# A change to a kernel

A Trainium2 kernel in raw Bass. Each change is traced through the code before it is run; then its result is given, and at the end why.

## The inputs

From the reference program:

~~~python
kernel_name = 'mk_vit_tower_d2_tok_img1024_r4_e45bf7'
~~~

The reference program's inputs, by name, type and shape:

~~~text
x: float32 [32, 3, 96, 96]
L0_tok_W_lin: float32 [256, 768]
L0_tok_b_lin: float32 [256]
L0_tok_class_token: float32 [1, 1, 256]
L0_tok_position_embeddings: float32 [1, 37, 256]
L0_attn_wq: float32 [16, 64, 256]
L0_attn_wk: float32 [16, 64, 256]
L0_attn_wv: float32 [16, 64, 256]
L0_attn_wo: float32 [256, 1024]
L0_ffn_w1: float32 [256, 1024]
L0_ffn_b1: float32 [1024]
L0_ffn_w2: float32 [1024, 256]
L0_ffn_b2: float32 [256]
L1_attn_Wq: float32 [256, 1024]
L1_attn_Wk: float32 [256, 1024]
L1_attn_Wv: float32 [256, 1024]
L1_attn_Wo: float32 [1024, 256]
L1_attn_bo: float32 [256]
L1_ffn_gate_weight: float32 [8, 256]
L1_ffn_w1: float32 [8, 1024, 256]
L1_ffn_b1: float32 [8, 1024]
L1_ffn_w2: float32 [8, 256, 1024]
L1_ffn_b2: float32 [8, 256]
~~~

## The kernel

This version passes the check below. Parts that the changes do not touch are left out, as marked.

~~~python
from contextlib import ExitStack
import concourse.bass as bass
from concourse import mybir
F32 = mybir.dt.float32
F32R = mybir.dt.float32r
BF16 = mybir.dt.bfloat16
I32 = mybir.dt.int32
ALU = mybir.AluOpType
ACT = mybir.ActivationFunctionType
AX_X = mybir.AxisListType.X
P = 128
B, C, IMG, PATCH = 32, 3, 96, 16
SIDE = IMG // PATCH
TOK = SIDE * SIDE + 1
D = 256
KD = D // P
KF = C * PATCH * PATCH // P
HEADS, DH = 16, 64
HD = HEADS * DH
KO = HD // P
FF = 1024
KH = FF // P
E = 8
TOPK = 4 * 256 * 6
NLOG = B * TOK * E
GI = 3
GW = GI * TOK + 1
NG = -(-B // GI)
NTOK = [min(GI, B - g * GI) * TOK for g in range(NG)]
T = (NG - 1) * GW + NTOK[-1]
GC = 3
CW = GC * GW
NC = -(-NG // GC)
CHUNKS = [(c * CW, min(CW, T - c * CW)) for c in range(NC)]
GROUPS = [list(range(c * GC, min((c + 1) * GC, NG))) for c in range(NC)]
QH = 4
NQ = HEADS // QH
QUADS = [(c, g, t) for c in range(NC) for g in GROUPS[c] for t in range(NQ)]
EPS = 1e-5
UNIT = 256.0
MAGIC = 1.5 * 2.0 ** 23
KNOT = 64.0
MAGIC_KNOT = MAGIC * KNOT
# ... lines 44 to 51 left out
S_B2M = S_B1M + E * KH
S_GATE = S_B2M + KD * E
S_END = S_GATE + KD * E
PIECE = KD * 1024
WSLOTS = 4
def vit_tower(nc, x, w_lin, weights, small, ident_in, mask_in, out):
    with ExitStack() as ctx:
        def sb(name, shape, dt=F32):
            return ctx.enter_context(nc.sbuf_tensor(name, shape, dt))
        def sem(name):
            return ctx.enter_context(nc.semaphore(name))
        h = sb("h", [P, KD, T])
        xn = sb("xn", [P, 2, KD, T], F32R)
        wslot = sb("wslot", [P, WSLOTS, 2, PIECE], F32R)
        raw = sb("raw", [P, 2, PIECE])
        hid = sb("hid", [P, 2, 2, KH * CW], F32R)
        work = sb("work", [P, HEADS, CW])
        vbuf = sb("vbuf", [P, 2, HD])
        probs = sb("probs", [P, 3, QH * GW])
        probsT = sb("probsT", [P, 2, QH * GW])
        xc = sb("xc", [P, 2, KD, CW])
        sq = sb("sq", [P, KD, CW])
        rs = sb("rs", [P, CW])
        rt = sb("rt", [P, CW])
        prm = sb("prm", [P, S_END])
# ... lines 77 to 79 left out
        gateR = sb("gateR", [P, 2, KD * E], F32R)
        ident = sb("ident", [P, P])
        identb = sb("identb", [P, P], BF16)
        maskf = sb("maskf", [P, 2, GW])
# ... lines 84 to 91 stand in the diff
        rsum = sb("rsum", [P, 4 * QH])
        logits = sb("logits", [P, NG * E])
        keys = sb("keys", [P, NG * E])
# ... lines 95 to 100 left out
        found = sb("found", [P, 1], I32)
        tryb = sb("tryb", [P, 1], I32)
        newb = sb("newb", [P, 1], I32)
        bank = {n: ctx.enter_context(nc.psum_tensor(n, [P, 512], F32))
                for n in ("D0", "D1", "S0", "S1", "T0", "T1", "O0", "O1")}
        BD = [bank["D0"], bank["D1"]]
        BS = [bank["S0"], bank["S1"]]
        BT = [bank["T0"], bank["T1"]]
        BO = [bank["O0"], bank["O1"]]
        BH = BD + BS
        small_in = sem("small_in")
        mats_in = sem("mats_in")
# ... lines 113 to 119 stand in the diff
        pool_line = sem("pool_line")
        consts = sem("consts")
        params = sem("params")
        masks = sem("masks")
        emb_mm = sem("emb_mm")
        h_set = sem("h_set")
        pads = sem("pads")
        ln_mean = [sem(f"ln_mean{n}") for n in range(4)]
        ln_xc = [sem(f"ln_xc{n}") for n in range(4)]
        ln_sq = [sem(f"ln_sq{n}") for n in range(4)]
        ln_var = [sem(f"ln_var{n}") for n in range(4)]
        ln_ln = [sem(f"ln_ln{n}") for n in range(4)]
        ln_rs = [sem(f"ln_rs{n}") for n in range(4)]
# ... lines 133 to 139 stand in the diff
        s_mm = [sem(f"s_mm{n}") for n in range(2)]
# ... lines 141 to 149 left out
        h_attn = [sem(f"h_attn{n}") for n in range(2)]
        ff1_mm = sem("ff1_mm")
        ff_t = sem("ff_t")
# ... lines 153 to 155 left out
        ff_knot = sem("ff_knot")
        ff_y0 = sem("ff_y0")
        ff_y1 = sem("ff_y1")
# ... lines 159 to 164 stand in the diff
        ff2_mm = sem("ff2_mm")
        ff2_ev = sem("ff2_ev")
        h_ff = sem("h_ff")
        log_mm = sem("log_mm")
# ... lines 169 to 172 left out
        gb_act = sem("gb_act")
# ... lines 174 to 177 left out
        m2_mm = sem("m2_mm")
        m_y = sem("m_y")
        h_moe = sem("h_moe")
        stored = sem("stored")
        FIRST_W = 1 + NC
        NSTART = FIRST_W + 2
        NPIECE = FIRST_W + len(weights)
        def piece_split(i):
            return (start_split, i + 1) if i < NSTART else (pool_split, i - NSTART + 1)
# ... lines 187 to 195 left out
        def place_free(i):
            if i < FIRST_W:
                return (emb_mm, KD * (i - 2)) if i >= 3 else None
            j = i - FIRST_W
            if j < WSLOTS - 1:
                return None
            return [(emb_mm, KD * NC),
                    (qk_mm[0], 16 * (NC - 1) + 8), (qk_mm[0], 16 * NC), (v_mm[0], 2 * NG), (out_mm[0], KD * NC),
                    (ff1_mm, KH * NC), (ff2_mm, KD * NC),
                    (qk_mm[1], 16 * (NC - 1) + 8), (qk_mm[1], 16 * NC), (v_mm[1], 2 * NG), (out_mm[1], KD * NC),
                    ][j - 3] if j < 14 else ((m1_mm, m2_mm)[j % 2], (KH, KD)[j % 2] * NC * ((j - 14) // 2 + 1))
        W_QKVO = [0, 6]
        W_FF, W_MOE = 4, 10
# ... lines 209 to 214 left out
        def cols(g):
            return slice(g * GW, g * GW + NTOK[g])
        def ff_bufs(s):
            w = CHUNKS[s // KH][1]
            return [work[:, 5 * (s % 3) + k, 0:w] for k in range(5)]
        def ff_pool_diff(pool, s):
# ... lines 221 to 226 stand in the diff
            nc.gpsimd.tensor_tensor(y0, y0, v, ALU.add).then_inc(ff_sum, 1)
        def moe_add(pool, e, c, dc):
            a, w = CHUNKS[c]
            j = (e * NC + c) * KD + dc
            pool.wait_ge(m_y, j + 1)
            if j >= KD * NC:
# ... lines 233 to 238 stand in the diff
            return work[:, 4 + j % 4, :]
        def moe_gate(e, c):
            return work[:, 8 + (e % 2) * NC + c, :]
        def heads_out(k, c, t, a, nt):
            m = QH * (t // 2)
# ... lines 244 to 249 stand in the diff
            sp.dma_start(prm[:, :], small).then_inc(small_in, 16)
            for i in range(NPIECE):
                if i >= 2:
                    sp.wait_ge(*piece_split(i - 2))
# ... lines 254 to 268 left out
            for c, (a, w) in enumerate(CHUNKS):
                sp.wait_ge(h_moe, KD * NC * (E - 1) + KD * (c + 1))
                sp.dma_start(out[:, :, a:a + w], h[:, :, a:a + w]).then_inc(stored, 16)
            sp.wait_ge(stored, 16 * NC)
        @block.gpsimd
# ... lines 274 to 326 stand in the diff
                        pe.wait_ge(h_set, KD * (c - 1) + dc + 1)
                    wl = [wslot[:, WSLOTS - 1, k, 0:KF * D].rearrange("p (a n) -> p a n", n=D) for k in range(2)]
                    split_products(pe, BD[dc][:, 0:w],
# ... lines 330 to 358 stand in the diff
                    a, w = CHUNKS[c]
                    pe.wait_ge(ln_out[n], c + 1)
                    for m in range(2 * KO):
                        j = 2 * KO * c + m
# ... lines 363 to 383 stand in the diff
                                       lambda i: normed(i, cols(g)),
                                       lambda i: [weight(v_w, k, HD)[:, i, half * 512:(half + 1) * 512]
                                                  for k in range(2)], KD, v_mm[l])
                def scores(q):
# ... lines 388 to 395 stand in the diff
                    pe.matmul(bank4, identb[0:nt, 0:nt], maskb[0:nt, l, :, 0:nt], start=True, stop=False,
                              skip_group_check=True)
                    r = DH * (t % 2)
                    for i, hd in enumerate(heads(t)):
                        mm = pe.matmul(BS[q % 2][0:nt, i * GW:i * GW + nt],
                                       work[r:r + DH, hd // 2, a:a + nt], work[r:r + DH, KO + hd // 2, a:a + nt],
                                       start=False, stop=(i == QH - 1), skip_group_check=True)
                    mm.then_inc(s_mm[l], 1)
                def transposes(q):
# ... lines 405 to 410 stand in the diff
                        mm = pe.transpose(BT[q % 2][0:nt, i * GW:i * GW + nt],
                                          probs[0:nt, q % 3, i * GW:i * GW + nt], ident[0:nt, 0:nt])
                    mm.then_inc(t_mm[l], 1)
# ... lines 414 to 439 left out
                for c in range(NC):
                    project_qk(c)
                    mine = [q for q in range(len(QUADS)) if QUADS[q][0] == c]
                    for q in mine + [mine[-1] + 1, mine[-1] + 2, mine[-1] + 3]:
# ... lines 444 to 448 left out
                            transposes(q - 2)
# ... lines 450 to 459 stand in the diff
                if c == 0:
                    wait_weight(pe, W_FF)
                for m in range(KH):
# ... lines 463 to 471 stand in the diff
                if c == 0:
                    wait_weight(pe, W_FF + 1)
                for dc in range(KD):
                    if c >= 1:
                        pe.wait_ge(ff2_ev, KD * (c - 1) + dc + 1)
# ... lines 477 to 497 stand in the diff
                          stop=True).then_inc(cnt_mm, 1)
            def moe_up(e, c):
                a, w = CHUNKS[c]
                if c == 0:
                    wait_weight(pe, W_MOE + 2 * e)
                for m in range(KH):
                    s = (e * NC + c) * KH + m
                    if s >= 4:
                        pe.wait_ge(m_gelu, s - 3)
# ... lines 507 to 515 stand in the diff
                    if j >= 2:
                        pe.wait_ge(gb_act, j - 1)
# ... lines 518 to 524 left out
            def moe_down(e, c):
# ... lines 526 to 530 left out
                for dc in range(KD):
                    if j >= 1:
                        pe.wait_ge(m_y, KD * (j - 1) + dc + 1)
# ... lines 534 to 544 stand in the diff
                    spread_gates(e)
                if n >= 1:
                    moe_down(*steps[n - 1])
            moe_down(*steps[-1])
        @block.scalar
        def _(act):
            done = [0]
            def link(ins):
                done[0] += 1
                ins.then_inc(act_line, 1)
                act.wait_ge(act_line, done[0])
            def high_part(i):
                act.wait_ge(raw_in[i % 2], 16 * (i // 2 + 1))
                if place_free(i):
                    act.wait_ge(*place_free(i))
                nc.scalar.activation(piece_place(i)[0], raw[:, i % 2, 0:piece_size(i)],
                                     ACT.Copy).then_inc(high_ready, 1)
            for i in range(FIRST_W):
# ... lines 563 to 592 stand in the diff
                        act.wait_ge(o_mm[l], NQ * (g - 1))
                    nc.scalar.activation(vbuf[0:NTOK[g], g % 2, 0:512], BD[0][0:NTOK[g], :],
                                         ACT.Copy).then_inc(v_act[l], 1)
# ... lines 596 to 607 left out
                def high_out(pair):
# ... lines 609 to 613 left out
                    nc.scalar.activation(heads_out(0, c, t, a, nt), out_pair(pair, nt),
# ... lines 615 to 620 stand in the diff
                            move_v(QUADS[q][1])
                        if q in mine:
# ... lines 623 to 633 stand in the diff
                if s >= 3:
                    act.wait_ge(ff_sum, s - 2)
                nc.scalar.activation(v, BH[s % 4][:, 0:CHUNKS[s // KH][1]], ACT.Identity,
                                     bias=b1u[:, s % KH:s % KH + 1], scale=UNIT).then_inc(ff_t, 1)
            def ff_shape(s):
# ... lines 639 to 644 left out
                nc.scalar.activation(v, v, ACT.Relu, scale=0.25).then_inc(ff_relu, 1)
# ... lines 646 to 663 stand in the diff
                    act.wait_ge(gb_mm, j + 1)
                    if e >= 2:
                        act.wait_ge(m_y, KD * ((e - 2) * NC + c + 1))
                    nc.scalar.activation(moe_gate(e, c)[:, 0:w], BT[j % 2][:, 0:w], ACT.Copy).then_inc(gb_act, 1)
            for s in range(E * NC * KH):
# ... lines 669 to 679 stand in the diff
            done = [0]
# ... lines 681 to 684 left out
            def link(ins):
                dve.wait_ge(dve_line, tick(ins))
# ... lines 687 to 705 left out
            def set_h(c):
                for dc in range(KD):
                    dve.wait_ge(emb_mm, KD * c + dc + 1)
                    for g in GROUPS[c]:
                        ni = NTOK[g] // TOK
                        a = g * GW - CHUNKS[c][0]
                        ins = nc.vector.tensor_tensor(
                            h[:, dc, cols(g)].rearrange("p (i n) -> p i n", n=TOK),
# ... lines 714 to 719 stand in the diff
            for c in range(NC):
# ... lines 721 to 726 stand in the diff
                for i in range(QH):
                    ins = nc.vector.tensor_copy(maskb[:, l, i, :], maskf[:, l, :])
            ins.then_inc(masks, 1)
# ... lines 730 to 766 stand in the diff
                        dve.wait_ge(o_mm[l], NQ * (g - 1))
                    nc.vector.tensor_copy(vbuf[0:NTOK[g], g % 2, 512:HD], BD[1][0:NTOK[g], :]).then_inc(v_dve[l], 1)
# ... lines 769 to 803 left out
                def add_out(c):
                    a, w = CHUNKS[c]
                    for dc in range(KD):
                        dve.wait_ge(out_mm[l], KD * c + dc + 1)
                        if l == 0:
                            ins = nc.vector.tensor_tensor(h[:, dc, a:a + w], BD[dc][:, 0:w], h[:, dc, a:a + w],
                                                          ALU.add)
                        else:
                            ins = nc.vector.scalar_tensor_tensor(
                                h[:, dc, a:a + w], BD[dc][:, 0:w], prm[:, S_BO + dc:S_BO + dc + 1],
# ... lines 814 to 820 stand in the diff
# ... lines 821 to 827 left out
# ... lines 828 to 838 stand in the diff
                dve.wait_ge(ff_t, s + 1)
                nc.vector.tensor_scalar(v, v, MAGIC, MAGIC, ALU.add, ALU.subtract).then_inc(ff_v, 1)
# ... lines 841 to 855 stand in the diff
                v, a, kn, y0, y1 = ff_bufs(s)
                c, m = s // KH, s % KH
                w = CHUNKS[c][1]
# ... lines 859 to 866 left out
            def ff_out(c):
                a, w = CHUNKS[c]
                for dc in range(KD):
                    dve.wait_ge(ff2_mm, KD * c + dc + 1)
                    t = rt[:, 0:w]
                    nc.vector.tensor_scalar(t, BO[dc][:, 0:w], b2u[:, dc:dc + 1], MAGIC, ALU.add,
                                            ALU.add).then_inc(ff2_ev, 1)
                    dve.wait_ge(ff2_ev, KD * c + dc + 1)
# ... lines 875 to 880 stand in the diff
                if s >= 1:
                    ff_interp(s - 1)
                if s < NS:
# ... lines 884 to 902 stand in the diff
                    link(nc.vector.tensor_scalar(tryb[:, :], found[:, :], 1 << bit, None, ALU.bitwise_or))
                src, than = (logits, 0.0) if i == 0 else (keys, tryb[:, 0:1].bitcast(F32))
                nc.vector.tensor_scalar(below[:, :], src[:, :], than, None, ALU.is_lt, ALU.add,
                                        accum_out=count[:, i % 2:i % 2 + 1]).then_inc(cnt_ready, 1)
                dve.wait_ge(cnt_mm, i + 1)
                total = BT[1][:, 0:1]
                if i == 0:
                    link(nc.vector.tensor_scalar(sign[:, :], total, TOPK / D, -2.0, ALU.is_ge, ALU.mult))
                    link(nc.vector.tensor_scalar(sign[:, :], sign[:, :], 1.0, None, ALU.add))
                    link(nc.vector.tensor_scalar(rank[:, :], sign[:, :], (2 * TOPK - NLOG - 1) / (2 * D),
                                                 (NLOG + 1) / (2 * D), ALU.mult, ALU.add))
                    for rows, a, b in ((NTOK[0], 0, full), (NTOK[-1], full, NG * E)):
                        link(nc.vector.tensor_scalar(keys[0:rows, a:b], logits[0:rows, a:b], sign[0:rows, 0:1],
                                                     None, ALU.mult))
                else:
                    link(nc.vector.tensor_scalar(newb[:, :], total, rank[:, 0:1], float(1 << bit), ALU.is_lt,
                                                 ALU.mult))
                    link(nc.vector.tensor_tensor(found[:, :], found[:, :], newb[:, :], ALU.bitwise_or))
            def gate():
                link(nc.vector.tensor_scalar(kth[:, :], found[:, :].bitcast(F32), sign[:, 0:1], None, ALU.mult))
                link(nc.vector.scalar_tensor_tensor(gates[0:NTOK[0], 0:full], logits[0:NTOK[0], 0:full],
                                                    kth[0:NTOK[0], 0:1], logits[0:NTOK[0], 0:full],
                                                    ALU.is_ge, ALU.mult))
                nc.vector.scalar_tensor_tensor(gates[0:NTOK[-1], full:], logits[0:NTOK[-1], full:],
                                               kth[0:NTOK[-1], 0:1], logits[0:NTOK[-1], full:],
                                               ALU.is_ge, ALU.mult).then_inc(gates_ready, 1)
            def moe_split(s):
# ... lines 930 to 933 left out
                if j >= 2:
                    dve.wait_ge(m2_mm, KD * (j - 1))
                high, low = (hid[:, j % 2, k, m * CW:m * CW + w] for k in range(2))
                nc.vector.tensor_copy(high, moe_g(s)[:, 0:w]).then_inc(m_high, 1)
# ... lines 938 to 962 stand in the diff
# ... lines 963 to 1007 left out
~~~

## The check

Each version is built for the chip and then run in the instruction-level simulator with its race detector on. The run must end, and the outputs must be finite and agree with the reference within bounds. A version can fail by a data race, a semaphore race, a deadlock, NaN or inf, wrong values, a read of memory that it has not written, or a refusal by the build. The simulator fills memory that was never written with NaN and refuses most reads of bytes that still belong to an earlier tile.

## Change 1, to the kernel above

~~~diff
--- before.py
+++ after.py
@@ -84,8 +84,8 @@
         maskb = sb("maskb", [P, 2, QH, GW], BF16)
         mean_w = sb("mean_w", [P, P])
         c_eps = sb("c_eps", [P, 1])
-        c_zero = sb("c_zero", [P, 1])
-        c_knot = sb("c_knot", [P, 1])
+        c_knot0 = sb("c_knot0", [P, 1])
+        c_knot1 = sb("c_knot1", [P, 1])
         negmax = sb("negmax", [P, 4 * QH])
         maxes = sb("maxes", [P, 4 * QH])
         sums = sb("sums", [P, 4 * QH])
@@ -113,7 +113,6 @@
         raw_in = [sem("raw_in0"), sem("raw_in1")]
         high_ready = sem("high_ready")
         start_split = sem("start_split")
-        pool_high = sem("pool_high")
         pool_split = sem("pool_split")
         dve_line = sem("dve_line")
         act_line = sem("act_line")
@@ -133,7 +132,6 @@
         ln_out = [sem(f"ln_out{n}") for n in range(4)]
         qk_mm = [sem(f"qk_mm{n}") for n in range(2)]
         qk_act = [sem(f"qk_act{n}") for n in range(2)]
-        qk_dve = [sem(f"qk_dve{n}") for n in range(2)]
         v_mm = [sem(f"v_mm{n}") for n in range(2)]
         v_act = [sem(f"v_act{n}") for n in range(2)]
         v_dve = [sem(f"v_dve{n}") for n in range(2)]
@@ -159,6 +157,7 @@
         ff_dy = sem("ff_dy")
         ff_frac = sem("ff_frac")
         ff_lin = sem("ff_lin")
+        y0_gated = sem("y0_gated")
         ff_q = sem("ff_q")
         ff_sum = sem("ff_sum")
         ff_hid = sem("ff_hid")
@@ -221,6 +220,9 @@
             v, a, kn, y0, y1 = ff_bufs(s)
             pool.wait_ge(ff_y1, s + 1)
             nc.gpsimd.tensor_tensor(y1, y1, y0, ALU.subtract).then_inc(ff_dy, 1)
+            pool.wait_ge(ff_dy, s + 1)
+            pool.wait_ge(ff_frac, s + 1)
+            nc.gpsimd.tensor_tensor(a, a, y1, ALU.mult).then_inc(ff_lin, 1)
         def ff_pool_sum(pool, s):
             v, a, kn, y0, y1 = ff_bufs(s)
             pool.wait_ge(ff_q, s + 1)
@@ -233,6 +235,17 @@
                 pool.wait_ge(h_moe, j - KD * NC + 1)
             nc.gpsimd.tensor_tensor(h[:, dc, a:a + w], h[:, dc, a:a + w], moe_y(j)[:, 0:w],
                                     ALU.add).then_inc(h_moe, 1)
+        def moe_first(pool, j):
+            c, dc = j // KD, j % KD
+            a, w = CHUNKS[c]
+            pool.wait_ge(gb_act, c + 1)
+            pool.wait_ge(m_y, j + 1)
+            y = moe_y0(j)[:, 0:w]
+            nc.gpsimd.tensor_tensor(y, y, moe_gate(0, c)[:, 0:w], ALU.mult).then_inc(y0_gated, 1)
+            pool.wait_ge(y0_gated, j + 1)
+            nc.gpsimd.tensor_tensor(h[:, dc, a:a + w], h[:, dc, a:a + w], y, ALU.add).then_inc(h_moe, 1)
+        def moe_y0(j):
+            return vbuf[:, j // 3, j % 3 * CW:(j % 3 + 1) * CW] if j < 6 else probs[:, j - 6, 0:CW]
         def moe_g(s):
             return work[:, s % 4, :]
         def moe_y(j):
@@ -244,6 +257,8 @@
             return hid[:, c % 2, k, :].rearrange("p (m n) -> p m n", n=CW)[:, m:m + QH, a:a + nt]
         def out_pair(pair, nt):
             return BO[pair % 2][:, 0:QH * GW].rearrange("p (m n) -> p m n", n=GW)[:, :, 0:nt]
+        def qk_sides(l, c):
+            return [(2 * l, 2), (2 * l, 3)] if c == 0 else [(2 * l + 1, c - 1)]
         block = ctx.enter_context(nc.Block())
         @block.sync
         def _(sp):
@@ -274,53 +289,55 @@
         def _(pool):
             nc.gpsimd.memset(mean_w[:, :], 1.0 / D).then_inc(consts, 1)
             nc.gpsimd.memset(c_eps[:, :], EPS).then_inc(consts, 1)
-            nc.gpsimd.memset(c_zero[:, :], 0.0).then_inc(consts, 1)
-            nc.gpsimd.memset(c_knot[:, :], -KNOT / UNIT).then_inc(consts, 1)
+            nc.gpsimd.memset(c_knot0[:, :], MAGIC_KNOT / UNIT).then_inc(consts, 1)
+            nc.gpsimd.memset(c_knot1[:, :], (MAGIC_KNOT - KNOT) / UNIT).then_inc(consts, 1)
             nc.gpsimd.memset(logits[:, :], BIG).then_inc(consts, 1)
             nc.gpsimd.memset(keys[:, :], BIG).then_inc(consts, 1)
             nc.gpsimd.memset(gates[:, :], 0.0).then_inc(consts, 1)
             def split(i):
-                pool.wait_ge(raw_in[i % 2], 16 * (i // 2 + 1))
-                if place_free(i):
-                    pool.wait_ge(*place_free(i))
+                pool.wait_ge(high_ready, i + 1)
                 high, low = piece_place(i)
-                nc.gpsimd.tensor_copy(high, raw[:, i % 2, :]).then_inc(pool_high, 1)
-                pool.wait_ge(pool_high, i - NSTART + 1)
                 nc.gpsimd.tensor_tensor(low, raw[:, i % 2, :], high.bitcast(F32),
                                         ALU.subtract).then_inc(pool_split, 1)
-            for i in range(NSTART, FIRST_W + 6):
+            for i in range(NSTART, FIRST_W + W_FF + 2):
                 split(i)
             for s in range(KH * NC + 1):
+                if s in (KH + 3, 2 * KH + 3):
+                    split(FIRST_W + W_FF + 2 + s // KH - 1)
                 if s >= 1:
                     ff_pool_sum(pool, s - 1)
                 if s < KH * NC:
                     ff_pool_diff(pool, s)
-            for i in range(FIRST_W + 6, FIRST_W + W_MOE + 4):
+            for i in range(FIRST_W + 8, FIRST_W + W_MOE + 4):
                 split(i)
-            for e in range(E):
+            for e in range(1, E):
                 for c in range(NC):
-                    if c == 0 and e >= 1 and e + 1 < E:
+                    if c == 0 and e + 1 < E:
                         for i in (2, 3):
                             split(FIRST_W + W_MOE + 2 * e + i)
+                    if e == 1 and c == 0:
+                        for j in range(KD * NC):
+                            moe_first(pool, j)
                     for dc in range(KD):
                         moe_add(pool, e, c, dc)
-        def split_products(pe, psum, w, xs, n, last_sem=None):
+        def split_products(pe, psum, w, xs, n, last_sem, between=None):
             k = 0
             for i in range(n):
                 (wh, wl), (xh, xl) = w(i), xs(i)
                 for a, b in ((wh, xh), (wh, xl), (wl, xh)):
                     mm = pe.matmul(psum, a, b, start=(k == 0), stop=(k == 3 * n - 1))
                     k += 1
-            if last_sem is not None:
-                mm.then_inc(last_sem, 1)
+                if between is not None and i == n // 2 - 1:
+                    between()
+            mm.then_inc(last_sem, 1)
         @block.tensor
         def _(pe):
             def hidden(slot, kk, a, w):
                 return [hid[:, slot, k, kk * CW + a:kk * CW + a + w] for k in range(2)]
             def normed(kk, sl):
                 return [xn[:, k, kk, sl] for k in range(2)]
-            pe.wait_ge(*piece_split(0))
-            for c, (a, w) in enumerate(CHUNKS):
+            def embed(c):
+                a, w = CHUNKS[c]
                 pe.wait_ge(*piece_split(1 + c))
                 for dc in range(KD):
                     if c >= 1:
@@ -330,29 +347,25 @@
                                    lambda i: [t[:, i, dc * P:(dc + 1) * P] for t in wl],
                                    lambda i: [hid[:, c % 2, k, i * w:(i + 1) * w] for k in range(2)],
                                    KF, emb_mm)
-            def layernorm(n, source, per):
-                if n == 0:
-                    pe.wait_ge(consts, 1)
-                def variance(c):
-                    a, w = CHUNKS[c]
-                    pe.wait_ge(ln_sq[n], c + 1)
-                    if c >= 2:
-                        pe.wait_ge(ln_rs[n], c - 1)
-                    for k in range(KD):
-                        mm = pe.matmul(BT[c % 2][:, 0:w], mean_w[:, :], sq[:, k, 0:w],
-                                       start=(k == 0), stop=(k == KD - 1))
-                    mm.then_inc(ln_var[n], 1)
-                for c, (a, w) in enumerate(CHUNKS):
-                    pe.wait_ge(source, per * (c + 1))
-                    if c >= 2:
-                        pe.wait_ge(ln_xc[n], c - 1)
-                    for k in range(KD):
-                        mm = pe.matmul(BS[c % 2][:, 0:w], mean_w[:, :], h[:, k, a:a + w],
-                                       start=(k == 0), stop=(k == KD - 1))
-                    mm.then_inc(ln_mean[n], 1)
-                    if c >= 1:
-                        variance(c - 1)
-                variance(NC - 1)
+            NORMED = [h_set, h_attn[0], h_ff, h_attn[1]]
+            def mean(n, c):
+                a, w = CHUNKS[c]
+                pe.wait_ge(NORMED[n], KD * (c + 1))
+                if c >= 1:
+                    pe.wait_ge(ln_xc[n], c)
+                for k in range(KD):
+                    mm = pe.matmul(BT[0][:, 0:w], mean_w[:, :], h[:, k, a:a + w],
+                                   start=(k == 0), stop=(k == KD - 1))
+                mm.then_inc(ln_mean[n], 1)
+            def variance(n, c):
+                a, w = CHUNKS[c]
+                pe.wait_ge(ln_sq[n], c + 1)
+                if c >= 1:
+                    pe.wait_ge(ln_out[n], c)
+                for k in range(KD):
+                    mm = pe.matmul(BT[1][:, 0:w], mean_w[:, :], sq[:, k, 0:w],
+                                   start=(k == 0), stop=(k == KD - 1))
+                mm.then_inc(ln_var[n], 1)
             def attention(l, n):
                 q_w, k_w, v_w, o_w = (W_QKVO[l] + i for i in range(4))
                 def project_qk(c):
@@ -363,21 +376,30 @@
                         wj = (q_w, k_w)[m // KO]
                         if c == 0 and m % KO == 0:
                             wait_weight(pe, wj)
-                        if j >= 2:
-                            pe.wait_ge((qk_act, qk_dve)[j % 2][l], j // 2)
-                        if m < 2 and c >= 1:
+                        if m >= 4:
+                            pe.wait_ge(qk_act[l], j - 3)
+                        elif m < 2 and c >= 1:
                             pe.wait_ge(h_attn[l], KD * (c - 1) + m + 1)
+                        elif m < 2 and l == 0:
+                            pe.wait_ge(h_set, KD * (NC - 1) + m + 1)
+                        elif l == 1 and c == 0:
+                            pe.wait_ge(ff_t, KH * NC - 3 + m)
                         mc = m % KO
-                        split_products(pe, BD[m % 2][:, 0:w],
+                        split_products(pe, BH[m % 4][:, 0:w],
                                        lambda i: [weight(wj, k, HD)[:, i, mc * P:(mc + 1) * P] for k in range(2)],
                                        lambda i: normed(i, slice(a, a + w)), KD, qk_mm[l])
+                        for k, side in enumerate(qk_sides(l, c)):
+                            if m == 8 * k:
+                                mean(*side)
+                            if m == 8 * k + 4:
+                                variance(*side)
                 def project_v(g):
                     if g == 0:
                         wait_weight(pe, v_w)
                     c = g // GC
                     for half in range(2):
                         if g % GC == 0:
-                            pe.wait_ge((qk_act, qk_dve)[half][l], KO * (c + 1))
+                            pe.wait_ge(qk_act[l], 2 * KO * (c + 1))
                         else:
                             pe.wait_ge((v_act, v_dve)[half][l], g)
                         split_products(pe, BD[half][0:NTOK[g], :],
@@ -388,8 +410,7 @@
                     c, g, t = QUADS[q]
                     nt, a = NTOK[g], g * GW - CHUNKS[c][0]
                     if t == 0 and g % GC == 0:
-                        pe.wait_ge(qk_act[l], KO * (c + 1))
-                        pe.wait_ge(qk_dve[l], KO * (c + 1))
+                        pe.wait_ge(qk_act[l], 2 * KO * (c + 1))
                     if q >= 2:
                         pe.wait_ge(s_exp[l], QH * (q - 1))
                     bank4 = BS[q % 2][0:nt, 0:QH * GW].rearrange("p (h n) -> p h n", h=QH)[:, :, 0:nt]
@@ -405,6 +426,8 @@
                     c, g, t = QUADS[q]
                     nt = NTOK[g]
                     pe.wait_ge(p_norm[l], q + 1)
+                    if t == 0 and g % GC == 0:
+                        pe.wait_ge(ln_out[qk_sides(l, c)[-1][0]], qk_sides(l, c)[-1][1] + 1)
                     if q >= 2:
                         pe.wait_ge(t_dve[l], q - 1)
                     for i in range(QH):
@@ -450,10 +473,18 @@
                         if q - 3 in mine:
                             values(q - 3)
                     project_out(c)
-            layernorm(0, h_set, KD)
+            pe.wait_ge(*piece_split(0))
+            embed(0)
+            embed(1)
+            pe.wait_ge(consts, 1)
+            mean(0, 0)
+            embed(2)
+            variance(0, 0)
+            mean(0, 1)
+            embed(3)
+            variance(0, 1)
             pe.wait_ge(masks, 2)
             attention(0, 0)
-            layernorm(1, h_attn[0], KD)
             def ff_up(c):
                 a, w = CHUNKS[c]
                 pe.wait_ge(ln_out[1], c + 1)
@@ -463,9 +494,17 @@
                     s = KH * c + m
                     if s >= 4:
                         pe.wait_ge(ff_t, s - 3)
+                    elif s < 2:
+                        pe.wait_ge(h_attn[0], KD * (NC - 1) + s + 1)
                     split_products(pe, BH[s % 4][:, 0:w],
                                    lambda i: [weight(W_FF, k, FF)[:, i, m * P:(m + 1) * P] for k in range(2)],
                                    lambda i: normed(i, slice(a, a + w)), KD, ff1_mm)
+                    if c == 0 and m == 0:
+                        mean(1, 3)
+                    if c == 0 and m == 4:
+                        variance(1, 3)
+                    if c >= 2 and m == 5:
+                        mean(2, c - 2)
             def ff_down(c):
                 a, w = CHUNKS[c]
                 pe.wait_ge(ff_hid, KH * (c + 1))
@@ -477,21 +516,23 @@
                     split_products(pe, BO[dc][:, 0:w],
                                    lambda i: [weight(W_FF + 1, k, D)[:, i, dc * P:(dc + 1) * P] for k in range(2)],
                                    lambda i: hidden(c % 2, i, 0, w), KH, ff2_mm)
+                    if c >= 1 and c <= 2 and dc == 0:
+                        variance(2, c - 1)
             for c in range(NC):
                 ff_up(c)
                 if c >= 1:
                     ff_down(c - 1)
             ff_down(NC - 1)
-            layernorm(2, h_ff, KD)
             attention(1, 2)
-            layernorm(3, h_attn[1], KD)
-            pe.wait_ge(params, 5)
-            for g in range(NG):
-                pe.wait_ge(ln_out[3], g // GC + 1)
-                split_products(pe, BO[0][0:NTOK[g], g * E:(g + 1) * E],
-                               lambda i: normed(i, cols(g)),
-                               lambda i: [gateR[:, k, i * E:(i + 1) * E] for k in range(2)], KD,
-                               log_mm)
+            mean(3, 3)
+            def router():
+                pe.wait_ge(params, 5)
+                for g in range(NG):
+                    pe.wait_ge(ln_out[3], g // GC + 1)
+                    split_products(pe, BO[0][0:NTOK[g], g * E:(g + 1) * E],
+                                   lambda i: normed(i, cols(g)),
+                                   lambda i: [gateR[:, k, i * E:(i + 1) * E] for k in range(2)], KD,
+                                   log_mm)
             def sum_counts(i):
                 pe.wait_ge(cnt_ready, i + 1)
                 pe.matmul(BT[1][:, 0:1], mean_w[:, :], count[:, i % 2:i % 2 + 1], start=True,
@@ -507,9 +548,10 @@
                     split_products(pe, BH[s % 4][:, 0:w],
                                    lambda i: [weight(W_MOE + 2 * e, k, FF)[:, i, m * P:(m + 1) * P] for k in range(2)],
                                    lambda i: normed(i, slice(a, a + w)), KD, m1_mm)
-                    if s < 16:
-                        sum_counts(2 * s)
-                        sum_counts(2 * s + 1)
+                    if s == 4:
+                        variance(3, 3)
+                    if m % 2 and 1 <= e * NC + c <= 4:
+                        sum_counts(8 * (e * NC + c - 1) + m // 2)
             def spread_gates(e):
                 for c, (a, w) in enumerate(CHUNKS):
                     j = e * NC + c
@@ -534,11 +576,16 @@
                     split_products(pe, BO[dc][:, 0:w],
                                    lambda i: [weight(W_MOE + 2 * e + 1, k, D)[:, i, dc * P:(dc + 1) * P]
                                               for k in range(2)],
-                                   lambda i: hidden(j % 2, i, 0, w), KH, m2_mm)
+                                   lambda i: hidden(j % 2, i, 0, w), KH, m2_mm,
+                                   between=(lambda: sum_counts(8 * j + 4 + 2 * dc)) if e == 0 else None)
+                    if e == 0:
+                        sum_counts(8 * j + 5 + 2 * dc)
             steps = [(e, c) for e in range(E) for c in range(NC)]
             for n, (e, c) in enumerate(steps):
                 moe_up(e, c)
-                if n == 1:
+                if n == 0:
+                    router()
+                if n == NC + 1:
                     pe.wait_ge(gates_ready, 1)
                     spread_gates(0)
                 if c == 1 and e >= 1:
@@ -563,30 +610,32 @@
                 high_part(i)
             act.wait_ge(consts, 7)
             act.wait_ge(small_in, 16)
-            def layernorm(n):
-                def square(c):
-                    w = CHUNKS[c][1]
-                    act.wait_ge(ln_xc[n], c + 1)
-                    if c >= 1:
-                        act.wait_ge(ln_var[n], c)
-                    nc.scalar.activation(sq[:, :, 0:w], xc[:, c % 2, :, 0:w], ACT.Square).then_inc(ln_sq[n], 1)
-                square(0)
-                for c, (a, w) in enumerate(CHUNKS):
-                    act.wait_ge(ln_var[n], c + 1)
-                    if c >= 1:
-                        act.wait_ge(ln_out[n], c)
-                    nc.scalar.activation(rt[:, 0:w], BT[c % 2][:, 0:w], ACT.Ln,
-                                         bias=c_eps[:, 0:1]).then_inc(ln_ln[n], 1)
-                    act.wait_ge(ln_ln[n], c + 1)
-                    nc.scalar.activation(rs[:, 0:w], rt[:, 0:w], ACT.Exp, scale=-0.5).then_inc(ln_rs[n], 1)
-                    if c + 1 < NC:
-                        square(c + 1)
+            def square(n, c):
+                w = CHUNKS[c][1]
+                act.wait_ge(ln_xc[n], c + 1)
+                if c >= 1:
+                    act.wait_ge(ln_var[n], c)
+                nc.scalar.activation(sq[:, :, 0:w], xc[:, c % 2, :, 0:w], ACT.Square).then_inc(ln_sq[n], 1)
+            def inv_root(n, c):
+                w = CHUNKS[c][1]
+                act.wait_ge(ln_var[n], c + 1)
+                if c >= 1:
+                    act.wait_ge(ln_out[n], c)
+                nc.scalar.activation(rt[:, 0:w], BT[1][:, 0:w], ACT.Ln,
+                                     bias=c_eps[:, 0:1]).then_inc(ln_ln[n], 1)
+                act.wait_ge(ln_ln[n], c + 1)
+                nc.scalar.activation(rs[:, 0:w], rt[:, 0:w], ACT.Exp, scale=-0.5).then_inc(ln_rs[n], 1)
             def attention(l):
                 def move_q(c):
                     w = CHUNKS[c][1]
-                    for m in range(0, 2 * KO, 2):
+                    for m in range(2 * KO):
                         act.wait_ge(qk_mm[l], 2 * KO * c + m + 1)
-                        nc.scalar.activation(work[:, m, 0:w], BD[0][:, 0:w], ACT.Copy).then_inc(qk_act[l], 1)
+                        nc.scalar.activation(work[:, m, 0:w], BH[m % 4][:, 0:w], ACT.Copy).then_inc(qk_act[l], 1)
+                        for k, side in enumerate(qk_sides(l, c)):
+                            if m == 8 * k + 2:
+                                square(*side)
+                            if m == 8 * k + 5:
+                                inv_root(*side)
                 def move_v(g):
                     act.wait_ge(v_mm[l], 2 * g + 1)
                     if g >= 2:
@@ -615,6 +664,9 @@
                                          ACT.Copy).then_inc(o_high[l], 1)
                 for c in range(NC):
                     move_q(c)
+                    if c == NC - 1:
+                        high_part(FIRST_W + W_QKVO[l] + 4)
+                        high_part(FIRST_W + W_QKVO[l] + 5)
                     mine = [q for q in range(len(QUADS)) if QUADS[q][0] == c]
                     for q in mine + [mine[-1] + 1, mine[-1] + 2, mine[-1] + 3]:
                         if q in mine and QUADS[q][2] == 0:
@@ -623,11 +675,13 @@
                             exps(q)
                         if q - 3 in mine and q % 2 == 0:
                             high_out((q - 3) // 2)
-            layernorm(0)
-            for i in range(FIRST_W, NSTART):
+            square(0, 0)
+            inv_root(0, 0)
+            square(0, 1)
+            inv_root(0, 1)
+            for i in range(FIRST_W, FIRST_W + 4):
                 high_part(i)
             attention(0)
-            layernorm(1)
             def ff_load(s):
                 v, a, kn, y0, y1 = ff_bufs(s)
                 act.wait_ge(ff1_mm, s + 1)
@@ -646,18 +700,29 @@
             def ff_knots(s):
                 v, a, kn, y0, y1 = ff_bufs(s)
                 act.wait_ge(ff_knot, s + 1)
-                nc.scalar.activation(y0, kn, ACT.Gelu, scale=-1.0 / UNIT).then_inc(ff_y0, 1)
-                nc.scalar.activation(y1, kn, ACT.Gelu, bias=c_knot[:, 0:1], scale=-1.0 / UNIT).then_inc(ff_y1, 1)
+                nc.scalar.activation(y0, kn, ACT.Gelu, bias=c_knot0[:, 0:1], scale=-1.0 / UNIT).then_inc(ff_y0, 1)
+                nc.scalar.activation(y1, kn, ACT.Gelu, bias=c_knot1[:, 0:1], scale=-1.0 / UNIT).then_inc(ff_y1, 1)
             NS = KH * NC
             ff_load(0)
+            square(1, 3)
             for s in range(NS):
                 ff_shape(s)
                 if s + 1 < NS:
                     ff_load(s + 1)
                 ff_knots(s)
-            layernorm(2)
+                if s == 3:
+                    inv_root(1, 3)
+                if s % KH == 1 and s // KH in (1, 2):
+                    high_part(FIRST_W + W_FF + 1 + s // KH)
+                if s % KH == 6 and s // KH >= 2:
+                    square(2, s // KH - 2)
+                if s % KH == 1 and s // KH == 3:
+                    inv_root(2, 0)
+            inv_root(2, 1)
+            for i in (8, 9):
+                high_part(FIRST_W + i)
             attention(1)
-            layernorm(3)
+            square(3, 3)
             def spread(e):
                 for c, (a, w) in enumerate(CHUNKS):
                     j = e * NC + c
@@ -669,11 +734,19 @@
                 e, c, m = s // (NC * KH), s // KH % NC, s % KH
                 w = CHUNKS[c][1]
                 act.wait_ge(m1_mm, s + 1)
+                if s == 6:
+                    inv_root(3, 3)
+                if s in (10, 12):
+                    high_part(FIRST_W + W_MOE + s // 2 - 3)
+                if e >= 1 and e + 1 < E and c == 0 and m in (1, 4):
+                    high_part(FIRST_W + W_MOE + 2 * e + 2 + m // 4)
                 if s >= 4:
                     act.wait_ge(m_hid, s - 3)
                 nc.scalar.activation(moe_g(s)[:, 0:w], BH[s % 4][:, 0:w], ACT.Gelu_apprx_tanh,
                                      bias=prm[:, S_B1M + e * KH + m:S_B1M + e * KH + m + 1]).then_inc(m_gelu, 1)
-                if c == 1 and m == KH - 1:
+                if c == 1 and m == KH - 1 and e >= 1:
+                    if e == 1:
+                        spread(0)
                     spread(e)
         @block.vector
         def _(dve):
@@ -714,6 +787,26 @@
                             BD[dc][:, a:a + NTOK[g]].rearrange("p (i n) -> p i n", n=TOK),
                             addT[:, dc:dc + 1, :].to_broadcast([P, ni, TOK]), ALU.add)
                     ins.then_inc(h_set, 1)
+            def center(n, c):
+                a, w = CHUNKS[c]
+                dve.wait_ge(ln_mean[n], c + 1)
+                mean = BT[0][:, 0:w].rearrange("p (a n) -> p a n", a=1).to_broadcast([P, KD, w])
+                nc.vector.tensor_tensor(xc[:, c % 2, :, 0:w], h[:, :, a:a + w], mean,
+                                        ALU.subtract).then_inc(ln_xc[n], 1)
+            def finish(n, c):
+                a, w = CHUNKS[c]
+                dve.wait_ge(ln_rs[n], c + 1)
+                r, t = rs[:, 0:w], rt[:, 0:w]
+                link(nc.vector.tensor_tensor(t, r, r, ALU.mult))
+                link(nc.vector.scalar_tensor_tensor(t, BT[1][:, 0:w], EPS, t, ALU.add, ALU.mult))
+                link(nc.vector.tensor_scalar(t, t, -0.5, 1.5, ALU.mult, ALU.add))
+                link(nc.vector.tensor_tensor(r, t, r, ALU.mult))
+                x2 = xc[:, c % 2, :, 0:w]
+                rb = rs[:, 0:w].rearrange("p (a n) -> p a n", a=1).to_broadcast([P, KD, w])
+                link(nc.vector.tensor_tensor(x2, x2, rb, ALU.mult))
+                link(nc.vector.tensor_copy(xn[:, 0, :, a:a + w], x2))
+                nc.vector.tensor_tensor(xn[:, 1, :, a:a + w], x2, xn[:, 0, :, a:a + w].bitcast(F32),
+                                        ALU.subtract).then_inc(ln_out[n], 1)
             low_part(0)
             low_part(1)
             dve.wait_ge(params, 3)
@@ -721,6 +814,10 @@
                 if c + 2 < FIRST_W:
                     low_part(c + 2)
                 set_h(c)
+                if c >= 1 and c <= 2:
+                    center(0, c - 1)
+                if c >= 2:
+                    finish(0, c - 2)
             dve.wait_ge(mats_in, 32)
             nc.vector.tensor_copy(identb[:, :], ident[:, :]).then_inc(masks, 1)
             for l in range(2):
@@ -730,37 +827,7 @@
             dve.wait_ge(emb_mm, KD * NC)
             nc.vector.memset(hid[:, :, :, :].rearrange("p s k (m n) -> p (s k m) n", n=GW)[:, :, GW - 1:GW].bitcast(F32),
                              0.0).then_inc(pads, 1)
-            def layernorm(n):
-                def center(c):
-                    a, w = CHUNKS[c]
-                    dve.wait_ge(ln_mean[n], c + 1)
-                    if c >= 2:
-                        dve.wait_ge(ln_out[n], c - 1)
-                    mean = BS[c % 2][:, 0:w].rearrange("p (a n) -> p a n", a=1).to_broadcast([P, KD, w])
-                    nc.vector.tensor_tensor(xc[:, c % 2, :, 0:w], h[:, :, a:a + w], mean,
-                                            ALU.subtract).then_inc(ln_xc[n], 1)
-                center(0)
-                for c, (a, w) in enumerate(CHUNKS):
-                    if c + 1 < NC:
-                        center(c + 1)
-                    dve.wait_ge(ln_rs[n], c + 1)
-                    r, t = rs[:, 0:w], rt[:, 0:w]
-                    link(nc.vector.tensor_tensor(t, r, r, ALU.mult))
-                    link(nc.vector.scalar_tensor_tensor(t, BT[c % 2][:, 0:w], EPS, t, ALU.add, ALU.mult))
-                    link(nc.vector.tensor_scalar(t, t, -0.5, 1.5, ALU.mult, ALU.add))
-                    link(nc.vector.tensor_tensor(r, t, r, ALU.mult))
-                    x2 = xc[:, c % 2, :, 0:w]
-                    rb = rs[:, 0:w].rearrange("p (a n) -> p a n", a=1).to_broadcast([P, KD, w])
-                    link(nc.vector.tensor_tensor(x2, x2, rb, ALU.mult))
-                    link(nc.vector.tensor_copy(xn[:, 0, :, a:a + w], x2))
-                    nc.vector.tensor_tensor(xn[:, 1, :, a:a + w], x2, xn[:, 0, :, a:a + w].bitcast(F32),
-                                            ALU.subtract).then_inc(ln_out[n], 1)
             def attention(l):
-                def move_k(c):
-                    w = CHUNKS[c][1]
-                    for m in range(1, 2 * KO, 2):
-                        dve.wait_ge(qk_mm[l], 2 * KO * c + m + 1)
-                        nc.vector.tensor_copy(work[:, m, 0:w], BD[1][:, 0:w]).then_inc(qk_dve[l], 1)
                 def move_v(g):
                     dve.wait_ge(v_mm[l], 2 * g + 2)
                     if g >= 2:
@@ -814,7 +881,9 @@
                                 h[:, dc, a:a + w], ALU.add, ALU.add)
                         ins.then_inc(h_attn[l], 1)
                 for c in range(NC):
-                    move_k(c)
+                    for side in qk_sides(l, c):
+                        center(*side)
+                        finish(*side)
                     mine = [q for q in range(len(QUADS)) if QUADS[q][0] == c]
                     for q in mine + [mine[-1] + 1, mine[-1] + 2, mine[-1] + 3]:
                         if q in mine and QUADS[q][2] == 0:
@@ -828,11 +897,9 @@
                         if q - 3 in mine and q % 2 == 0:
                             low_out((q - 3) // 2)
                     add_out(c)
-            layernorm(0)
             for i in range(FIRST_W, NSTART):
                 low_part(i)
             attention(0)
-            layernorm(1)
             NS = KH * NC
             def ff_round(s):
                 v = ff_bufs(s)[0]
@@ -841,15 +908,11 @@
             def ff_find(s):
                 v, a, kn, y0, y1 = ff_bufs(s)
                 dve.wait_ge(ff_abs, s + 1)
-                link(nc.vector.tensor_scalar(a, a, 16 * KNOT, (KNOT - 1) / 2, ALU.min, ALU.subtract))
-                nc.vector.tensor_scalar(kn, a, MAGIC_KNOT, MAGIC_KNOT, ALU.add, ALU.subtract).then_inc(ff_knot, 1)
+                nc.vector.tensor_scalar(kn, a, -(KNOT - 1) / 2, MAGIC_KNOT, ALU.add, ALU.add).then_inc(ff_knot, 1)
                 dve.wait_ge(ff_knot, s + 1)
-                nc.vector.tensor_tensor(a, kn, a, ALU.subtract).then_inc(ff_frac, 1)
+                nc.vector.scalar_tensor_tensor(a, kn, MAGIC_KNOT, a, ALU.subtract, ALU.subtract).then_inc(ff_frac, 1)
             def ff_interp(s):
                 v, a, kn, y0, y1 = ff_bufs(s)
-                dve.wait_ge(ff_dy, s + 1)
-                dve.wait_ge(ff_frac, s + 1)
-                nc.vector.scalar_tensor_tensor(a, a, -(KNOT - 1) / 2, y1, ALU.add, ALU.mult).then_inc(ff_lin, 1)
                 dve.wait_ge(ff_lin, s + 1)
                 nc.vector.scalar_tensor_tensor(y0, y0, KNOT, a, ALU.mult, ALU.subtract).then_inc(ff_q, 1)
             def ff_store(s):
@@ -875,6 +938,7 @@
                     link(nc.vector.tensor_scalar(t, t, MAGIC, 1.0 / UNIT, ALU.subtract, ALU.mult))
                     nc.vector.tensor_tensor(h[:, dc, a:a + w], h[:, dc, a:a + w], t, ALU.add).then_inc(h_ff, 1)
                     dve.wait_ge(h_ff, KD * c + dc + 1)
+            center(1, 3)
             for s in range(NS + 1):
                 if s < NS:
                     ff_round(s)
@@ -884,19 +948,26 @@
                     ff_find(s)
                 if s >= 1:
                     ff_store(s - 1)
-                if s >= 2 * KH and s % KH == 2:
+                if s == 4:
+                    finish(1, 3)
+                if 2 * KH <= s < NS and s % KH == 2:
                     ff_out(s // KH - 2)
+                if 2 * KH <= s < NS and s % KH == 6:
+                    center(2, s // KH - 2)
+                if s == 3 * KH + 2:
+                    finish(2, 0)
+            finish(2, 1)
             ff_out(NC - 2)
             ff_out(NC - 1)
-            layernorm(2)
             attention(1)
-            layernorm(3)
+            center(3, 3)
             full = (NG - 1) * E
-            dve.wait_ge(log_mm, NG)
-            dve.wait_ge(consts, 7)
-            link(nc.vector.tensor_copy(logits[0:NTOK[0], 0:full], BO[0][0:NTOK[0], 0:full]))
-            link(nc.vector.tensor_copy(logits[0:NTOK[-1], full:], BO[0][0:NTOK[-1], full:NG * E]))
-            link(nc.vector.memset(found[:, :], 0))
+            def start_search():
+                dve.wait_ge(log_mm, NG)
+                dve.wait_ge(consts, 7)
+                link(nc.vector.tensor_copy(logits[0:NTOK[0], 0:full], BO[0][0:NTOK[0], 0:full]))
+                link(nc.vector.tensor_copy(logits[0:NTOK[-1], full:], BO[0][0:NTOK[-1], full:NG * E]))
+                link(nc.vector.memset(found[:, :], 0))
             def search(i):
                 if i > 0:
                     bit = 31 - i
@@ -938,25 +1009,41 @@
                 dve.wait_ge(m_high, s + 1)
                 nc.vector.tensor_tensor(low, moe_g(s)[:, 0:w], high.bitcast(F32), ALU.subtract).then_inc(m_hid, 1)
             def moe_out(e, c):
+                for dc in range(KD):
+                    moe_out1(e, c, dc)
+            def moe_out1(e, c, dc):
                 w = CHUNKS[c][1]
-                for dc in range(KD):
+                if True:
                     j = (e * NC + c) * KD + dc
                     dve.wait_ge(m2_mm, j + 1)
+                    if e == 0:
+                        nc.vector.tensor_scalar(moe_y0(j)[:, 0:w], BO[dc][:, 0:w],
+                                                prm[:, S_B2M + dc * E:S_B2M + dc * E + 1], None,
+                                                ALU.add).then_inc(m_y, 1)
+                        return
                     dve.wait_ge(gb_act, e * NC + c + 1)
-                    if j >= 4:
-                        dve.wait_ge(h_moe, j - 3)
+                    dve.wait_ge(h_moe, max(j - 3, 1))
                     nc.vector.scalar_tensor_tensor(
                         moe_y(j)[:, 0:w], BO[dc][:, 0:w], prm[:, S_B2M + dc * E + e:S_B2M + dc * E + e + 1],
                         moe_gate(e, c)[:, 0:w], ALU.add, ALU.mult).then_inc(m_y, 1)
             steps = [(e, c) for e in range(E) for c in range(NC)]
             for s in range(E * NC * KH):
-                if s < 16:
-                    search(2 * s)
-                    search(2 * s + 1)
-                if s == 15:
-                    gate()
+                n, m = s // KH, s % KH
                 moe_split(s)
-                if s % KH == 4 and s >= 2 * KH:
+                if s == 5:
+                    finish(3, 3)
+                if s == KH - 1:
+                    start_search()
+                if m % 2 and 1 <= n <= 4:
+                    search(8 * (n - 1) + m // 2)
+                if m == KH - 1 and 1 <= n <= 4:
+                    for i in range(4, 8):
+                        search(8 * (n - 1) + i)
+                        if i % 2:
+                            moe_out1(*steps[n - 1], (i - 4) // 2)
+                    if n == 4:
+                        gate()
+                if s % KH == 4 and s >= (NC + 2) * KH:
                     moe_out(*steps[s // KH - 2])
             moe_out(*steps[-2])
             moe_out(*steps[-1])
~~~

### Trace

1. Hunks in order.
- Constants: `c_knot0`/`c_knot1` replace `c_zero`/`c_knot`. `pool_high` and `qk_dve` go; `y0_gated` comes.
- Pool: `ff_pool_diff` takes the `ff_lin` multiply. `moe_first`/`moe_y0` (vbuf, probs) are new. `split` waits on `high_ready`, because ACT now makes every high part.
- PE: layernorm becomes `mean` (BT[0]) and `variance` (BT[1]), spread over `embed`, `project_qk`, `ff_up`, `ff_down` and `moe_up`. `project_qk` uses four BH banks. `router` runs after the first `moe_up`. `sum_counts` is spread over n=1..4 and `moe_down`. `spread_gates(0)` moves to n=5.
- ACT: `square`, `inv_root` and `high_part` are interleaved; `move_q` moves all 16 tiles.
- DVE: `center`/`finish` are interleaved, `ff_find` is rewritten, `search` is spread out, and e=0 outputs stay ungated.

2. Sizes: NG=11, GW=112, CW=336, NC=4, KD=2, KH=8, FIRST_W=5, NSTART=7, and 26 weights. Do the ACT high parts come in piece order? Weights 0..3 come before attention(0), 4 and 5 at its chunk 3, 6 and 7 at FF s=9 and 17, then 8 and 9, then 10 and 11 at attention(1) chunk 3. Next are 12 and 13 at MoE s=10 and 12, then 14+ at e>=1, m=1 and 4. This matches `high_ready` counting up to `i + 1`. Pool splits in the same order. Closed.

3. Do the buffers fit? `moe_y0` takes three 336 columns, 1008 of vbuf's 1024, and `probs[:, 0..1, 0:336]` of 448. These are SBUF, so the Pool multiply is legal. `c_knot0` and `c_knot1` are memset before use, and ACT waits `consts, 7`. Fine.

4. Do BT[0] and BT[1] collide with the transposes? In chunk c>=1 `mean` waits `NORMED` = h_attn of the previous chunk, incremented by `add_out`, which DVE issues after its transpose copies. Going the other way, `transposes` waits `ln_out` at the first quad of each chunk. In FF, `mean(2,0)` at PE s=21 needs `ff_out(0)`, at DVE s=18, fed by `ff_down(0)` after `ff_up(1)`; satisfiable. Closed.

5. Does `ff_out(1)` (rt, DVE s=26) clash with `inv_root(2,0)` (rt, ACT s=25)? Before `ff_out`, DVE passes `ff_find(26)`, which waits `ff_abs` 27, the result of ACT's shape(26), issued after the Ln and Exp. The Trainium skill calls the ScalarE queue strict FIFO. `inv_root(2,1)` waits `ln_out` 1, and `finish(2,1)` precedes `ff_out(2)` on DVE. Closed as far as the printed lines go.

6. `moe_up` shows no `ln_out` wait before the router. Who orders xn chunk 0? Chunks 0..2 were awaited by `transposes` at attention(1) chunks 1..3, and `router`, after n=0, waits count 4. `finish(3,3)` on DVE s=5 needs `inv_root` at ACT s=6, which needs `m1_mm` 7 and `variance` at PE s=4. This can proceed. Does `moe_down(0,0)` overwrite BO[0] before the logits are copied? PE passes `sum_counts(0)`, which needs `cnt_ready` 1, after `start_search`. Closed.

7. Search pairing. PE calls `sum_counts(8 * (n - 1) + m // 2)` at odd m of n=1..4, then 4..7 of each eight inside `moe_down`. DVE searches at the same odd m, then four more at m=7. At n=1, DVE at s=15 runs search(4), whose sum is the `between` of `moe_down(0,0)`, already reachable on PE. Counts agree: 32 searches and 32 sums.

8. Does ACT's new `high_part` fit beside these sums at n=4 (e=1, c=0, s=32..39)? The line is `if e >= 1 and e + 1 < E and c == 0 and m in (1, 4): high_part(FIRST_W + W_MOE + 2 * e + 2 + m // 4)`.
- m=1 (s=33): j = 10+2+2+0 = 14. `place_free` gives `m1_mm` >= 8*4*1 = 32, already met.
- m=4 (s=36): j = 15. `place_free` picks `m2_mm`, with 2*4*((15-14)//2+1) = 8. ACT therefore waits `m2_mm` >= 8 before gelu(36).

9. Who raises `m2_mm` to 8? `moe_down` posts 2 per step: (0,0) at n=1, (0,1) at n=2, (0,2) at n=3, giving 6. The last two come from `moe_down(0,3)`, called at n=4 as `moe_down(*steps[n - 1])`, after all of `moe_up(1,0)`.

10. Can PE finish `moe_up(1,0)` while ACT stands before gelu(36)? The bank waits alone allow it: s=39 asks `m_gelu` >= 36, and gelus 0..35 give exactly 36. The added line `if m % 2 and 1 <= e * NC + c <= 4` also applies, because e*NC+c = 4. After m=5 (s=37) PE runs `sum_counts(26)`, which waits `cnt_ready` >= 27.

11. Who posts `cnt_ready` 27? DVE's search(26): 8*3 + 5//2 = 26, at n=4, m=5, so s=37. In that loop `moe_split(s)` stands before the search, so DVE must first pass `moe_split(36)` and `moe_split(37)`. Each copies `moe_g(s)`, which is `work[:, s % 4, :]`, the output of gelu(s). The first lines of `moe_split`, where its `m_gelu` wait would stand, are left out; but the copy consumes that gelu, and gelu(36) in turn is held to `m_hid` >= 33, so this is a handshake per s.

12. The cycle: ACT before gelu(36) waits `m2_mm` 8. PE must first pass `sum_counts(26)`, which waits `cnt_ready` 27. DVE must first pass `moe_split(36)`, which needs gelu(36). Can an earlier search supply the count? At s=35 (m=3) DVE reaches search(25), so `cnt_ready` is 26, one short. s=36 has m=4, even, and its `moe_out` needs s >= 48. No other engine posts to `cnt_ready` in the printed lines. Nothing escapes.

13. Does the wait depend on timing? If weight 15's raw load were late, ACT would stall sooner in the same `high_part`. No schedule can give `m2_mm` 8 before `moe_up(1,0)` ends. At e>=2 the sums are over, so the same `high_part` is harmless there: PE can reach m=7 on 4 banks.

14. Remaining places. `moe_first` on Pool and `spread_gates(0)` at n=5 come later. `spread(0)` on ACT at s=47 pairs with PE's n=5, and `moe_y` slots are guarded by `h_moe`. No clash is seen, but execution would not get there.

15. Weighing: no race found in the traced phases before e=1. The stall of steps 8 to 12 closes over ACT, PE and DVE on every schedule, given that `moe_split` waits for its gelu. The forecast is that the run stops in `moe_up(1,0)` with those three engines waiting on one another.

Verdict before the run: it deadlocks (chance of passing: 4 in 100).

### Result

The version deadlocked.

~~~text
DeadlockException: Deadlock detected!
simulate(): machine quiescent with 40 timeline(s) still parked — deadlock:
  core 0 I-13004: parked on SemWait { wait: SyncWait { sync_type: semaphore, id: 201, ant_name: Some("m_gelu"), wait_mode: sem_ge_imm, wait_value: Some(37), wait_reg: None }, receive_overhead_ns: 11 }
  core 0 I-384: parked on SemWait { wait: SyncWait { sync_type: semaphore, id: 104, ant_name: Some("high_ready"), wait_mode: sem_ge_imm, wait_value: Some(21), wait_reg: None }, receive_overhead_ns: 35 }
  core 0 I-5111: parked on SemWait { wait: SyncWait { sync_type: semaphore, id: 195, ant_name: Some("cnt_ready"), wait_mode: sem_ge_imm, wait_value: Some(27), wait_reg: None }, receive_overhead_ns: 29 }
~~~

## Trying a fix

Steps 8 to 12 found this. In the message, `cnt_ready` 27 is PE's `sum_counts(26)`, `m_gelu` 37 is likely DVE's `moe_split(36)`, and `high_ready` 21 is Pool's `split(20)`, weight 15. ACT's own wait is not among the lines shown. The second high part must follow `moe_down(e - 1, 3)`.

~~~diff
--- before.py
+++ after.py
@@ -739,6 +739,6 @@
                 if s in (10, 12):
                     high_part(FIRST_W + W_MOE + s // 2 - 3)
-                if e >= 1 and e + 1 < E and c == 0 and m in (1, 4):
-                    high_part(FIRST_W + W_MOE + 2 * e + 2 + m // 4)
+                if e >= 1 and e + 1 < E and (c, m) in ((0, 1), (1, 0)):
+                    high_part(FIRST_W + W_MOE + 2 * e + 2 + c)
                 if s >= 4:
                     act.wait_ge(m_hid, s - 3)
~~~

At c=1, m=0 ACT has already waited for `m1_mm` 41, which PE raises after `moe_down(0,3)`, so `m2_mm` 8 is met. The piece order stays 14, 15. Pool splits weight 15 later, but `moe_first` needs ACT's `spread(0)` at s=47 anyway, and DVE first needs `h_moe` at s=52. The unreached gate, `h_moe` and `moe_y` phases were traced and look ordered; a race in left-out lines there remains the main risk. Chance of passing: 86 in 100.

The patched version passed the check.

The run confirms that the cycle is gone and shows no fault in the phases behind it; the patched version was not run on a chip. The patch cures the fault and keeps the change. It gives up the earlier place of one high part per expert, so Pool's low part of that weight also waits longer. The try's reading of `m_gelu` 37 rests on a left-out wait of `moe_split`. No other place needs mending.

## Why change 1 failed

A wait may stand in front of an instruction only if what raises its count can be reached without that instruction. Here `place_free` asks for the end of `moe_down(e - 1, 3)`, and the gelus of chunk 0 feed the way there. In the kernel before the change Pool made this high part and did the waiting, so gelus were not held.

A chip would hang too: the Trainium skill's page on debugging hangs lists unsatisfiable semaphore waits as a cause.

The trace in hindsight. The forecast of a deadlock was right, and steps 8 to 12 decided it. Step 11 rested on `moe_split`'s left-out wait; the 37 in the message bears it out.

The last sentence of step 13 is false: "At e>=2 the sums are over, so the same `high_part` is harmless there". At e=2, m=4 (s=68), j=17 and `place_free` asks `m2_mm` 16; steps up to (1,2) give 14. `moe_down(1,3)` waits `m_y` >= 13 (taking its left-out j as e*NC+c), posted by `moe_out(1,2)` on DVE at s=68, after `moe_split(68)`, which needs the held gelu(68). That second cycle was not run. In the patched version the `high_part` stands at s=72, where ACT has waited for `m1_mm` 73, which PE raises after `moe_down(1,3)`.

To carry over. When a wait for a free weight slot moves onto an engine that feeds others in order, work out which step posts the awaited count, and check that every engine can reach that step without the instructions now queued behind the wait, for each later trip too.
